# A change to a kernel

A Trainium2 kernel in Tile for eight cores. Each change is traced through the code before it is run; then its result is given, and at the end why.

## The inputs

From the reference program:

~~~python
kernel_name = 'mk_adj_resnorm_d4_adj_r2_63b20f'
~~~

The reference program's inputs, by name, type and shape, before any split over the cores:

~~~text
x: bfloat16 [64, 128, 128]
adj: bfloat16 [64, 128, 128]
L0_gnn_W: bfloat16 [128, 256]
L0_gnn_b: bfloat16 [128]
L1_gnn_W: bfloat16 [128, 128]
L1_gnn_a: bfloat16 [256]
L2_gnn_weight: bfloat16 [128, 128]
L2_gnn_bias: bfloat16 [128]
L3_gnn_W1: bfloat16 [256, 128]
L3_gnn_b1: bfloat16 [128]
L3_gnn_W2: bfloat16 [128, 128]
L3_gnn_b2: bfloat16 [128]
L3_gnn_gamma: bfloat16 [128]
L3_gnn_beta: bfloat16 [128]
~~~

## The kernel

This version passes the check below. Lines that stand in the diff are not repeated here, as marked.

~~~python
from concourse import mybir, bass
from concourse.masks import make_identity
BF = mybir.dt.bfloat16
F32 = mybir.dt.float32
AF = mybir.ActivationFunctionType
# ... lines 6 to 12 stand in the diff
    s = ("core_a", "core_b", "hbm")
    return {"x": (s, None, None), "adj": (s, None, None)}
def kernel(tc, ins, outs):
    nc = tc.nc
    V, S, G, T = nc.vector, nc.scalar, nc.gpsimd, nc.tensor
    out = outs[0]
# ... lines 19 to 32 stand in the diff
            return pp.tile(shape, dt, name="pre", tag="pre")
        S.preload_act_table_set("natural_log_exp_and_others")
        xs = cp.tile([128, NB, 128], BF, name="xs")
        adj = cp.tile([128, NB, 128], BF, name="adj")
        w0 = cp.tile([128, 256], BF, name="w0")
        b0r = cp.tile([1, 128], BF, name="b0r")
        w1 = cp.tile([128, 129], BF, name="w1")
        a_bc = cp.tile([128, 256], BF, name="a_bc")
        w2 = cp.tile([128, 128], BF, name="w2")
        b2l_bc = cp.tile([128, 128], BF, name="b2l_bc")
        w31 = cp.tile([128, 2, 128], BF, name="w31")
        w32 = cp.tile([128, 128], BF, name="w32")
        b31r = cp.tile([1, 128], BF, name="b31r")
        rows = cp.tile([128, 3, 128], BF, name="rows")
        cols = cp.tile([128, 2], BF, name="cols")
        D = nc.sync.dma_start
        def bc(ap, n):
            return ap.unsqueeze(0).broadcast_to([128, n])
        S.dma_start(out=w0[:], in_=ins["L0_gnn_W"][:, :])
        D(out=xs[:, 0:2, :], in_=ins["x"][0:2].rearrange("b n d -> n b d"))
        D(out=adj[:, 0:2, :], in_=ins["adj"][0:2].rearrange("b n d -> n b d"))
        D(out=b0r[:], in_=ins["L0_gnn_b"][:].unsqueeze(0))
        D(out=w1[:, 0:128], in_=ins["L1_gnn_W"][:, :])
        D(out=a_bc[:], in_=bc(ins["L1_gnn_a"][:], 256))
        D(out=w2[:], in_=ins["L2_gnn_weight"][:, :])
        D(out=b2l_bc[:], in_=bc(ins["L2_gnn_bias"][:], 128))
        D(out=xs[:, 2:NB, :], in_=ins["x"][2:NB].rearrange("b n d -> n b d"))
        D(out=adj[:, 2:NB, :], in_=ins["adj"][2:NB].rearrange("b n d -> n b d"))
        D(out=w31[:], in_=ins["L3_gnn_W1"][:, :].rearrange("(t h) k -> h t k", t=2))
        D(out=b31r[:], in_=ins["L3_gnn_b1"][:].unsqueeze(0))
        D(out=w32[:], in_=ins["L3_gnn_W2"][:, :])
        for k, nme in enumerate(["L3_gnn_b2", "L3_gnn_gamma", "L3_gnn_beta"]):
            D(out=rows[:, k, :], in_=bc(ins[nme][:], 128))
        with nc.allow_non_contiguous_dma(reason="bias columns"):
            D(out=cols[:, 0:1], in_=ins["L3_gnn_b1"][:].unsqueeze(1))
            D(out=cols[:, 1:2], in_=ins["L3_gnn_b2"][:].unsqueeze(1))
        ident = cp.tile([128, 128], BF, name="ident")
        make_identity(nc, ident[:])
        ones1 = cp.tile([1, 128], BF, name="ones1")
        V.memset(ones1[:], 1.0)
        onesd = cp.tile([128, 128], BF, name="onesd")
        V.memset(onesd[:], 1.0 / 128)
        epsc = cp.tile([128, 1], F32, name="epsc")
        V.memset(epsc[:], EPS)
        wab = cp.tile([128, 256], BF, name="wab")
        warep = cp.tile([128, 2, 128], BF, name="warep")
        w2c = cp.tile([128, 128], BF, name="w2c")
        w2g = cp.tile([128, 128], BF, name="w2g")
        b2cg = cp.tile([128, 128], BF, name="b2cg")
        b2col = cp.tile([128, 1], F32, name="b2col")
        nb1 = cp.tile([128, 1], F32, name="nb1")
        w2cT = cp.tile([128, 128], BF, name="w2cT")
        deg = cp.tile([128, NB], F32, name="deg")
        rdeg = cp.tile([128, NB], F32, name="rdeg")
        dis = cp.tile([128, NB], F32, name="dis")
        def setup_l0():
            p = psum([128, 2, 128], BF)
            T.transpose(p[:, 0, :], w0[:, 0:128], ident[:])
            T.transpose(p[:, 1, :], w0[:, 128:256], ident[:])
            S.copy(wab[:], p[:].rearrange("p a b -> p (a b)"))
        def setup_l1():
            tmpa = cp.tile([128, 2, 128], F32, name="tmpa")
            V.tensor_tensor(tmpa[:], w1[:, 0:128].unsqueeze(1).broadcast_to([128, 2, 128]),
                            a_bc[:].rearrange("p (t o) -> p t o", t=2), ALU.mult)
            wa = cp.tile([128, 2], F32, name="wa")
            V.reduce_sum(wa[:], tmpa[:], axis=X)
            V.tensor_copy(w1[:, 128:129], wa[:, 1:2])
            V.tensor_copy(warep[:], wa[:].unsqueeze(2).broadcast_to([128, 2, 128]))
        def setup_l3():
            mean2 = cp.tile([128, 2], F32, name="mean2")
            V.reduce_sum(mean2[:, 0:1], w32[:], axis=X)
            V.reduce_sum(mean2[:, 1:2], rows[:, 0, :], axis=X)
            V.tensor_scalar(mean2[:], mean2[:], 1.0 / 128, None, ALU.mult)
            V.tensor_scalar(w2c[:], w32[:], mean2[:, 0:1], None, ALU.subtract)
            V.scalar_tensor_tensor(w2g[:], w32[:], mean2[:, 0:1], rows[:, 1, :], ALU.subtract, ALU.mult)
            V.scalar_tensor_tensor(b2cg[:], rows[:, 0, :], mean2[:, 1:2], rows[:, 1, :], ALU.subtract, ALU.mult)
            V.tensor_scalar(b2col[:], cols[:, 1:2], mean2[:, 1:2], None, ALU.subtract)
            V.tensor_scalar(nb1[:], cols[:, 0:1], -1.0, None, ALU.mult)
            p = psum([128, 128], BF)
            T.transpose(p[:], w2c[:], ident[:])
            S.copy(w2cT[:], p[:])
        def setup_deg(sl):
            n = sl.stop - sl.start
            V.reduce_sum(deg[:, sl], adj[:, sl, :], axis=X)
            V.reciprocal(rdeg[:, sl], deg[:, sl])
        def setup_dis():
            d1 = cp.tile([128, NB], F32, name="d1")
            V.tensor_scalar(d1[:], deg[:], 1.0, None, ALU.add)
            z1 = cp.tile([128, NB], F32, name="z1")
            V.tensor_scalar(z1[:], d1[:], 0.0, None, ALU.is_equal)
            V.tensor_tensor(d1[:], d1[:], z1[:], ALU.add)
            S.activation(d1[:], d1[:], AF.Ln)
            S.activation(d1[:], d1[:], AF.Exp, scale=-0.5)
            V.tensor_scalar(z1[:], z1[:], -1.0, 1.0, ALU.mult, ALU.add)
            V.tensor_tensor(dis[:], d1[:], z1[:], ALU.mult)
        def ln_stats(r):
            st = wp.tile([128, 6], F32, name="st")
            V.bn_stats(st[:], r)
            mv = wp.tile([128, 2], F32, name="mv")
            V.bn_aggr(mv[:], st[:])
            return mv
        def ln_rstd(mv):
            rs = wp.tile([128, 1], F32, name="rs")
            S.activation(rs[:], mv[:, 1:2], AF.Ln, bias=epsc[:, 0:1])
            S.activation(rs[:], rs[:], AF.Exp, scale=-0.5)
            return rs
# ... lines 139 to 323 stand in the diff
            if is_p(c):
                V.tensor_scalar(mts[c][:], mts[c][:], 0.0, None, ALU.max)
                return
            d = st_[c // 8]
            q = c % 8
# ... lines 329 to 335 stand in the diff
            mT = mts[t // 2]
            hh = t % 2
            y = yp.tile([128, 8, 128], F32, name="y")
            T.matmul(y[:, 0:4, :].rearrange("p a b -> p (a b)")[:, 0:WARM], w2c[:], mT[:, hh * 8:hh * 8 + 4, :].rearrange("p a b -> p (a b)")[:, 0:WARM],
                     start=True, stop=True)
            for k in range(2):
                T.matmul(y[:, k * 4:(k + 1) * 4, :].rearrange("p a b -> p (a b)"), w2c[:],
                         mT[:, hh * 8 + k * 4:hh * 8 + (k + 1) * 4, :].rearrange("p a b -> p (a b)"), start=True, stop=True)
            return y
        def sq_half(t, y):
# ... lines 346 to 369 stand in the diff
            ve = d["ve"]
            S.activation(ve[:], ve[:], AF.Ln, bias=epsc[:, 0:1])
            S.activation(ve[:], ve[:], AF.Exp, scale=-0.5)
            w = kp.tile([128, 128], BF, name="w")
            G.tensor_tensor(w[:], ve[:], d["aT"], ALU.mult)
            d["w"] = w
        def f_chunk(f):
# ... lines 377 to 482 stand in the diff
~~~

## The check

Each version is built for the chip and then run in the instruction-level simulator with its race detector on. The run must end, and the outputs must be finite and agree with the reference within bounds. A version can fail by a data race, a semaphore race, a deadlock, NaN or inf, wrong values, a read of memory that it has not written, or a refusal by the build. The simulator fills memory that was never written with NaN and refuses most reads of bytes that still belong to an earlier tile. Tile gives a tile its slot at its first write; tiles of one tag take their slots in the order in which the code first writes them, while other ready work may be reordered; a deadlock over slots is found when the kernel is built.

## Change 1, to the kernel above

~~~diff
--- before.py
+++ after.py
@@ -6,7 +6,7 @@
 ALU = mybir.AluOpType
 X = mybir.AxisListType.X
 NB = 8
-PSET = (1, 3, 5, 7)
+PCH = frozenset(c for c in range(5, 64) if c % 2)
 WARM = 128
 EPS = 1e-5
 def input_shard_spec():
@@ -19,14 +19,14 @@
     from contextlib import ExitStack
     with ExitStack() as es:
         cp = es.enter_context(tc.tile_pool(name="const", bufs=1))
-        wp = es.enter_context(tc.tile_pool(name="work", bufs=3))
-        kp = es.enter_context(tc.tile_pool(name="keep", bufs=5))
+        wp = es.enter_context(tc.tile_pool(name="work", bufs=2))
+        kp = es.enter_context(tc.tile_pool(name="keep", bufs=4))
         bp = es.enter_context(tc.tile_pool(name="big", bufs=3))
-        mp = es.enter_context(tc.tile_pool(name="mt", bufs=5))
+        mp = es.enter_context(tc.tile_pool(name="mt", bufs=4))
         dp = es.enter_context(tc.tile_pool(name="dram", bufs=5, space=bass.MemoryType.DRAM))
         yp = es.enter_context(tc.tile_pool(name="yps", bufs=2, space=bass.MemoryType.PSUM))
         ap = es.enter_context(tc.tile_pool(name="aps", bufs=1, space=bass.MemoryType.PSUM))
-        pp = es.enter_context(tc.tile_pool(name="pps", bufs=2, space=bass.MemoryType.PSUM))
+        pp = es.enter_context(tc.tile_pool(name="pps", bufs=3, space=bass.MemoryType.PSUM))
         E = mybir.EngineType
         es.enter_context(tc.manual_schedule(engines={E.PE, E.Activation, E.DVE, E.Pool}))
         def psum(shape, dt=F32):
@@ -139,185 +139,221 @@
         def ln_apply(outap, r, mv, rs):
             V.tensor_scalar(outap, r, mv[:, 0:1], rs[:, 0:1], ALU.subtract, ALU.mult)
         st_ = {}
-        def prelude(b):
-            x = xs[:, b, :]
-            A = adj[:, b, :]
+        def pair_ln_stats(r, mv):
+            for j in range(2):
+                st = wp.tile([128, 6], F32, name="st")
+                V.bn_stats(st[:], r[:, j, :])
+                V.bn_aggr(mv[:, j, :], st[:])
+        def pair_rstd(mv):
+            rs = wp.tile([128, 2], F32, name="rs2")
+            S.activation(rs[:], mv[:, :, 1], AF.Ln, bias=epsc[:, 0:1])
+            S.activation(rs[:], rs[:], AF.Exp, scale=-0.5)
+            return rs
+        def pair_apply(o, r, mv, rs):
+            for j in range(2):
+                V.tensor_scalar(o[:, j, :], r[:, j, :], mv[:, j, 0:1], rs[:, j:j + 1], ALU.subtract, ALU.mult)
+        def wt(shape, name, dt=BF, tag=None):
+            return wp.tile(shape, dt, name=name, tag=tag or name)
+        def kt(shape, name, dt=BF):
+            return kp.tile(shape, dt, name=name)
+        def prelude(pr):
+            b0 = 2 * pr
+            bs = (b0, b0 + 1)
+            x = xs[:, b0:b0 + 2, :]
+            p = psum([128, 2, 2, 128], BF)
+            for j, b in enumerate(bs):
+                T.transpose(p[:, j, 0, :], xs[:, b, :], ident[:])
+                T.transpose(p[:, j, 1, :], adj[:, b, :], ident[:])
+            yield "E"
+            xaT = kt([128, 2, 2, 128], "xaT")
+            S.copy(xaT[:], p[:])
+            yield "P"
+            p = psum([128, 2, 256])
+            for j in range(2):
+                T.matmul(p[:, j, :], xaT[:, j, 0, :], wab[:], start=True, stop=False)
+                T.matmul(p[:, j, 0:128], ones1[:], b0r[:], start=False, stop=True)
+            yield "E"
+            pu = wt([128, 2, 256], "pu")
+            S.copy(pu[:], p[:])
+            yield "P"
+            p = psum([128, 2, 128])
+            for j, b in enumerate(bs):
+                T.matmul(p[:, j, :], adj[:, b, :], pu[:, j, 128:256], start=True, stop=True)
+            yield "E"
+            t = wt([128, 2, 128], "t")
+            for j, b in enumerate(bs):
+                V.scalar_tensor_tensor(t[:, j, :], p[:, j, :], rdeg[:, b:b + 1], pu[:, j, 0:128], ALU.mult, ALU.add)
+            r = wt([128, 2, 128], "r")
+            V.scalar_tensor_tensor(r[:], t[:], 0.0, x, ALU.max, ALU.add)
+            mv = wt([128, 2, 2], "mv2", F32)
+            pair_ln_stats(r, mv)
+            yield "E"
+            rs = pair_rstd(mv)
+            yield "E"
+            x1 = wt([128, 2, 128], "x1")
+            pair_apply(x1, r, mv, rs)
+            yield "P"
             p = psum([128, 2, 128], BF)
-            T.transpose(p[:, 0, :], x, ident[:])
-            T.transpose(p[:, 1, :], A, ident[:])
-            yield 1
-            xaT = kp.tile([128, 2, 128], BF, name="xaT")
-            S.copy(xaT[:], p[:])
-            xT, aT = xaT[:, 0, :], xaT[:, 1, :]
-            yield 1
-            p = psum([128, 256])
-            T.matmul(p[:], xT, wab[:], start=True, stop=False)
-            T.matmul(p[:, 0:128], ones1[:], b0r[:], start=False, stop=True)
-            yield 1
-            pu = wp.tile([128, 256], BF, name="pu")
-            S.copy(pu[:], p[:])
-            yield 1
-            p = psum([128, 128])
-            T.matmul(p[:], A, pu[:, 128:256], start=True, stop=True)
-            yield 1
-            t = wp.tile([128, 128], F32, name="t")
-            V.scalar_tensor_tensor(t[:], p[:], rdeg[:, b:b + 1], pu[:, 0:128], ALU.mult, ALU.add)
-            r = wp.tile([128, 128], F32, name="r")
-            V.scalar_tensor_tensor(r[:], t[:], 0.0, x, ALU.max, ALU.add)
-            mv = ln_stats(r[:])
-            yield 1
-            yield 1
-            rs = ln_rstd(mv)
-            yield 1
-            yield 1
-            x1 = wp.tile([128, 128], BF, name="x1")
-            ln_apply(x1[:], r[:], mv, rs)
-            yield 1
-            p = psum([128, 128], BF)
-            T.transpose(p[:], x1[:], ident[:])
-            yield 1
-            x1T = wp.tile([128, 128], BF, name="x1T")
+            for j in range(2):
+                T.transpose(p[:, j, :], x1[:, j, :], ident[:])
+            yield "E"
+            x1T = wt([128, 2, 128], "x1T", tag="xT")
             S.copy(x1T[:], p[:])
-            yield 1
-            p = psum([128, 385])
-            T.matmul(p[:, 0:128], warep[:, 0, :], x1T[:], start=True, stop=True)
-            T.matmul(p[:, 128:256], warep[:, 1, :], x1T[:], start=True, stop=True)
-            T.matmul(p[:, 256:385], x1T[:], w1[:], start=True, stop=True)
-            yield 1
-            nsm = wp.tile([128, 1], F32, name="nsm")
-            V.reduce_max(nsm[:], p[:, 128:256], axis=X)
-            sm = nsm[:, 0:1]
-            hx = wp.tile([128, 129], BF, name="hx")
-            G.memset(hx[:, 128:129], 1.0)
-            S.copy(hx[:, 0:128], p[:, 256:384])
-            yield 1
-            yield 1
-            pq = wp.tile([128, 2], F32, name="pq")
-            V.tensor_scalar(pq[:, 0:1], p[:, 384:385], sm, None, ALU.subtract)
-            V.tensor_scalar(pq[:, 1:2], pq[:, 0:1], 0.2, None, ALU.mult)
-            ab = wp.tile([128, 2, 128], F32, name="ab")
-            V.tensor_scalar(ab[:, 0, :], p[:, 0:128], sm, 0.0, ALU.add, ALU.min)
-            V.scalar_tensor_tensor(ab[:, 1, :], p[:, 0:128], sm, ab[:, 0, :], ALU.add, ALU.subtract, reverse1=True)
-            yield 1
-            yield 1
+            yield "P"
+            p = psum([128, 2, 2, 128])
+            for j in range(2):
+                T.matmul(p[:, j, 1, :], warep[:, 1, :], x1T[:, j, :], start=True, stop=True)
+                T.matmul(p[:, j, 0, :], warep[:, 0, :], x1T[:, j, :], start=True, stop=True)
+            ph = psum([128, 2, 129])
+            for j in range(2):
+                T.matmul(ph[:, j, :], x1T[:, j, :], w1[:], start=True, stop=True)
+            yield "E"
+            sm = wt([128, 2], "sm", F32)
+            V.reduce_max(sm[:], p[:, :, 1, :], axis=X)
+            s8 = wt([128, 2, 2], "s8", F32)
+            V.tensor_scalar(s8[:, 0, :], sm[:], 0.8, None, ALU.mult)
+            V.tensor_scalar(s8[:, 1, :], sm[:], -0.8, None, ALU.mult)
+            pq = wt([128, 2, 2], "pq", F32)
+            V.tensor_tensor(pq[:, 0, :], ph[:, :, 128], sm[:], ALU.subtract)
+            V.tensor_scalar(pq[:, 1, :], pq[:, 0, :], 0.2, None, ALU.mult)
+            hx = wt([128, 2, 129], "hx")
+            G.memset(hx[:, :, 128:129], 1.0)
+            S.copy(hx[:, :, 0:128], ph[:, :, 0:128])
+            yield "E"
+            AB = wt([128, 2, 2, 128], "AB")
             S.activation(pq[:], pq[:], AF.Exp)
-            AB = wp.tile([128, 2, 128], BF, name="AB")
-            S.activation(AB[:], ab[:], AF.Exp, scale=0.8)
-            yield 1
-            yield 1
-            ET = wp.tile([128, 128], BF, name="ET")
-            t1 = wp.tile([128, 128], BF, name="t1")
-            V.tensor_scalar(t1[:], AB[:, 1, :], pq[:, 1:2], None, ALU.mult)
-            V.scalar_tensor_tensor(ET[:], AB[:, 0, :], pq[:, 0:1], t1[:], ALU.mult, ALU.max)
-            yield 1
-            p = psum([128, 257])
-            T.matmul(p[:, 0:128], aT, hx[:, 0:128], start=True, stop=True)
-            T.matmul(p[:, 128:257], ET[:], hx[:], start=True, stop=True)
-            yield 1
-            aw = wp.tile([128, 128], F32, name="aw")
-            S.copy(aw[:], p[:, 0:128])
-            rd = wp.tile([128, 1], F32, name="rd")
-            V.reciprocal(rd[:], p[:, 256:257])
-            yield 1
-            yield 1
-            o = wp.tile([128, 128], F32, name="o")
-            V.scalar_tensor_tensor(o[:], p[:, 128:256], rd[:, 0:1], aw[:], ALU.mult, ALU.add)
-            r = wp.tile([128, 128], F32, name="r")
-            V.scalar_tensor_tensor(r[:], o[:], 0.2, o[:], ALU.mult, ALU.max)
-            r2 = wp.tile([128, 128], F32, name="r2")
-            V.tensor_tensor(r2[:], r[:], x1[:], ALU.add)
-            mv = ln_stats(r2[:])
-            yield 1
-            yield 1
-            rs = ln_rstd(mv)
-            yield 1
-            yield 1
-            x2 = wp.tile([128, 128], BF, name="x2")
-            ln_apply(x2[:], r2[:], mv, rs)
-            yield 1
-            p = psum([128, 128], BF)
-            T.transpose(p[:], x2[:], ident[:])
-            yield 1
-            x2T = wp.tile([128, 128], BF, name="x2T")
+            for j in range(2):
+                S.activation(AB[:, j, 0, :], p[:, j, 0, :], AF.Exp, scale=0.8, bias=s8[:, 0, j:j + 1])
+                S.activation(AB[:, j, 1, :], p[:, j, 0, :], AF.Exp, scale=-0.8, bias=s8[:, 1, j:j + 1])
+            yield "P"
+            p = psum([128, 2, 128])
+            for j in range(2):
+                T.matmul(p[:, j, :], xaT[:, j, 1, :], hx[:, j, 0:128], start=True, stop=True)
+            yield "E"
+            for j in range(2):
+                for h in range(2):
+                    V.tensor_scalar(AB[:, j, h, :], AB[:, j, h, :], 1.0, pq[:, h, j:j + 1], ALU.min, ALU.mult)
+            ET = wt([128, 2, 128], "ET")
+            V.tensor_tensor(ET[:], AB[:, :, 0, :], AB[:, :, 1, :], ALU.max)
+            aw = wt([128, 2, 128], "aw")
+            S.copy(aw[:], p[:])
+            yield "P"
+            p = psum([128, 2, 129])
+            for j in range(2):
+                T.matmul(p[:, j, :], ET[:, j, :], hx[:, j, :], start=True, stop=True)
+            yield "E"
+            rd = wt([128, 2], "rd", F32)
+            V.reciprocal(rd[:], p[:, :, 128])
+            o = wt([128, 2, 128], "o", tag="t")
+            for j in range(2):
+                V.scalar_tensor_tensor(o[:, j, :], p[:, j, 0:128], rd[:, j:j + 1], aw[:, j, :], ALU.mult, ALU.add)
+            r1 = wt([128, 2, 128], "r1")
+            V.scalar_tensor_tensor(r1[:], o[:], 0.2, o[:], ALU.mult, ALU.max)
+            r = wt([128, 2, 128], "r")
+            V.tensor_tensor(r[:], r1[:], x1[:], ALU.add)
+            mv = wt([128, 2, 2], "mv2", F32)
+            pair_ln_stats(r, mv)
+            yield "E"
+            rs = pair_rstd(mv)
+            yield "E"
+            x2 = wt([128, 2, 128], "x2")
+            pair_apply(x2, r, mv, rs)
+            yield "P"
+            p = psum([128, 2, 128], BF)
+            for j in range(2):
+                T.transpose(p[:, j, :], x2[:, j, :], ident[:])
+            xb = wt([128, 2, 128], "xb")
+            G.tensor_tensor(xb[:], x2[:], b2l_bc[:].unsqueeze(1).broadcast_to([128, 2, 128]), ALU.add)
+            yield "E"
+            x2T = wt([128, 2, 128], "x2T", tag="xT")
             S.copy(x2T[:], p[:])
-            xb = wp.tile([128, 128], F32, name="xb")
-            G.tensor_tensor(xb[:], x2[:], b2l_bc[:], ALU.add)
-            yield 1
-            p = psum([128, 128])
-            T.matmul(p[:], x2T[:], w2[:], start=True, stop=True)
-            yield 1
-            s = wp.tile([128, 128], BF, name="s")
-            S.activation(s[:], p[:], AF.Copy, scale=dis[:, b:b + 1])
-            yield 1
-            p = psum([128, 128])
-            T.matmul(p[:], aT, s[:], start=True, stop=False)
-            T.matmul(p[:], ident[:], s[:], start=False, stop=True)
-            yield 1
-            r = wp.tile([128, 128], F32, name="r")
-            V.scalar_tensor_tensor(r[:], p[:], dis[:, b:b + 1], xb[:], ALU.mult, ALU.add)
-            mv = ln_stats(r[:])
-            yield 1
-            yield 1
-            rs = ln_rstd(mv)
-            yield 1
-            yield 1
-            x3 = kp.tile([128, 128], BF, name="x3")
-            ln_apply(x3[:], r[:], mv, rs)
-            yield 1
-            p = psum([128, 128], BF)
-            T.transpose(p[:], x3[:], ident[:])
-            yield 1
-            x3T = wp.tile([128, 128], BF, name="x3T")
+            yield "P"
+            p = psum([128, 2, 128])
+            for j in range(2):
+                T.matmul(p[:, j, :], x2T[:, j, :], w2[:], start=True, stop=True)
+            yield "E"
+            s = wt([128, 2, 128], "s", tag="ET")
+            for j, b in enumerate(bs):
+                S.activation(s[:, j, :], p[:, j, :], AF.Copy, scale=dis[:, b:b + 1])
+            yield "P"
+            p = psum([128, 2, 128])
+            for j in range(2):
+                T.matmul(p[:, j, :], xaT[:, j, 1, :], s[:, j, :], start=True, stop=False)
+                T.matmul(p[:, j, :], ident[:], s[:, j, :], start=False, stop=True)
+            yield "E"
+            r = wt([128, 2, 128], "r")
+            for j, b in enumerate(bs):
+                V.scalar_tensor_tensor(r[:, j, :], p[:, j, :], dis[:, b:b + 1], xb[:, j, :], ALU.mult, ALU.add)
+            mv = wt([128, 2, 2], "mv2", F32)
+            pair_ln_stats(r, mv)
+            yield "E"
+            rs = pair_rstd(mv)
+            yield "E"
+            x3 = kt([128, 2, 128], "x3")
+            pair_apply(x3, r, mv, rs)
+            yield "P"
+            p = psum([128, 2, 128], BF)
+            for j in range(2):
+                T.transpose(p[:, j, :], x3[:, j, :], ident[:])
+            yield "E"
+            x3T = wt([128, 2, 128], "x3T", tag="xT")
             S.copy(x3T[:], p[:])
-            yield 1
-            pq = psum([128, 4, 128])
-            p, p2 = pq[:, 0:2, :], pq[:, 2:4, :]
-            T.matmul(p.rearrange("p a b -> p (a b)"), x3T[:], w31[:].rearrange("p a b -> p (a b)"), start=True, stop=False)
-            T.matmul(p[:, 0, :], ones1[:], b31r[:], start=False, stop=True)
-            T.matmul(p2[:, 0, :], w31[:, 0, :], x3T[:], start=True, stop=True)
-            T.matmul(p2[:, 1, :], w31[:, 1, :], x3T[:], start=True, stop=True)
-            yield 1
-            uh = kp.tile([128, 2, 128], BF, name="uh")
-            S.copy(uh[:], p)
-            ud = dp.tile([128, 128], BF, name="ud")
-            D(out=ud[:], in_=uh[:, 0, :])
+            yield "P"
+            p = psum([128, 2, 2, 128])
+            T.matmul(p[:, 0, :, :], w31[:, 0, :], x3T[:], start=True, stop=True)
+            T.matmul(p[:, 1, :, :], w31[:, 1, :], x3T[:], start=True, stop=True)
+            ph = psum([128, 2, 2, 128])
+            for j in range(2):
+                T.matmul(ph[:, j, :, :], x3T[:, j, :], w31[:], start=True, stop=False)
+                T.matmul(ph[:, j, 0, :], ones1[:], b31r[:], start=False, stop=True)
+            yield "E"
+            nu = kt([128, 2, 128, 2], "nu")
+            S.activation(nu[:], p[:, 0, :, :].unsqueeze(3).broadcast_to([128, 2, 128, 2]), AF.Identity, scale=-1.0, bias=nb1[:, 0:1])
+            hjT = kt([128, 2, 128], "hjT")
+            V.tensor_copy(hjT[:], p[:, 1, :, :])
+            uh = kt([128, 2, 2, 128], "uh")
+            S.copy(uh[:], ph[:])
+            ud = dp.tile([128, 2, 128], BF, name="ud")
+            D(out=ud[:], in_=uh[:, :, 0, :])
+            nhj = kt([128, 2, 128], "nhj")
+            G.tensor_scalar(nhj[:], uh[:, :, 1, :], -1.0, None, ALU.mult)
+            yield "P"
+            p = psum([128, 2, 128])
+            T.matmul(p[:], w2c[:], nu[:, :, :, 0], start=True, stop=True)
+            yield "E"
+            cT = wt([128, 2, 128], "cT")
+            S.activation(cT[:], p[:], AF.Identity, scale=-1.0, bias=b2col[:, 0:1])
+            c2 = kt([128, 2, 128], "c2")
+            V.tensor_tensor(c2[:], cT[:], cT[:], ALU.mult)
+            for j, b in enumerate(bs):
+                for q in range(8):
+                    if is_p(b * 8 + q):
+                        G.memset(c2[:, j, q * 16:(q + 1) * 16], 0.0)
+            yield "P"
+            p = psum([128, 2, 128])
+            T.matmul(p[:], w2cT[:], cT[:], start=True, stop=True)
+            yield "E"
+            g2 = kt([128, 2, 128], "g2")
+            S.mul(g2[:], p[:], 2.0 / 128)
+            for j, b in enumerate(bs):
+                st_[b] = dict(x3=x3[:, j, :], aT=xaT[:, j, 1, :], hj=uh[:, j, 1, :], nhj=nhj[:, j, :], ud=ud[:, j, :],
+                              nu=nu[:, j, :, :], hjT=hjT[:, j, :], c2=c2[:, j, :], g2=g2[:, j, :])
+        def mf_load(b):
+            d = st_[b]
             mf = bp.tile([128, 128, 128], BF, name="mf")
-            for h in range(4):
-                D(out=mf[:, h * 32:(h + 1) * 32, :],
-                  in_=ud[h * 32:(h + 1) * 32, :].unsqueeze(0).broadcast_to([128, 32, 128]))
-            nhj = kp.tile([128, 128], BF, name="nhj")
-            G.tensor_scalar(nhj[:], uh[:, 1, :], -1.0, None, ALU.mult)
-            nu = kp.tile([128, 128, 2], BF, name="nu")
-            S.activation(nu[:], p2[:, 0, :].unsqueeze(2).broadcast_to([128, 128, 2]), AF.Identity, scale=-1.0, bias=nb1[:, 0:1])
-            hjT = kp.tile([128, 128], BF, name="hjT")
-            S.copy(hjT[:], p2[:, 1, :])
-            yield 1
-            p = psum([128, 128])
-            T.matmul(p[:], w2c[:], nu[:, :, 0], start=True, stop=True)
-            yield 1
-            cT = wp.tile([128, 128], BF, name="cT")
-            S.activation(cT[:], p[:], AF.Identity, scale=-1.0, bias=b2col[:, 0:1])
-            c2 = kp.tile([128, 128], BF, name="c2")
-            G.tensor_tensor(c2[:], cT[:], cT[:], ALU.mult)
-            for q in PSET:
-                G.memset(c2[:, q * 16:(q + 1) * 16], 0.0)
-            yield 1
-            p = psum([128, 128])
-            T.matmul(p[:], w2cT[:], cT[:], start=True, stop=True)
-            yield 1
-            g2 = kp.tile([128, 128], BF, name="g2")
-            S.mul(g2[:], p[:], 2.0 / 128)
-            st_[b] = dict(x3=x3, aT=aT, uh=uh, nhj=nhj, mf=mf, nu=nu, hjT=hjT, c2=c2, g2=g2)
-            yield 1
+            for h in range(2):
+                D(out=mf[:, h * 64:(h + 1) * 64, :],
+                  in_=d["ud"][h * 64:(h + 1) * 64, :].unsqueeze(0).broadcast_to([128, 64, 128]))
+            d["mf"] = mf
         mts, sqs = {}, {}
         def is_p(c):
-            return c % 8 in PSET
+            return c in PCH
         def p_chunk(c):
             d = st_[c // 8]
             q = c % 8
-            mT = mp.tile([128, 16, 128], BF, name="mT")
+            mT = mp.tile([128, 16, 128], BF, name="mTp")
             G.tensor_tensor(
-                mT[:], d["hjT"][:].unsqueeze(1).broadcast_to([128, 16, 128]),
+                mT[:], d["hjT"].unsqueeze(1).broadcast_to([128, 16, 128]),
                 d["nu"][:, q * 16:(q + 1) * 16, 0:1].broadcast_to([128, 16, 128]), ALU.subtract)
             mts[c] = mT
         def a_chunk(c):
@@ -329,7 +365,7 @@
             mT = mp.tile([128, 16, 128], BF, name="mT")
             V.tensor_tensor(
                 mT[:].rearrange("p i (j t) -> p i j t", t=2),
-                d["hjT"][:].rearrange("p (j t) -> p j t", t=2).unsqueeze(1).broadcast_to([128, 16, 64, 2]),
+                d["hjT"].rearrange("p (j t) -> p j t", t=2).unsqueeze(1).broadcast_to([128, 16, 64, 2]),
                 d["nu"][:, q * 16:(q + 1) * 16, :].unsqueeze(2).broadcast_to([128, 16, 64, 2]), ALU.max)
             mts[c] = mT
         def b_half(t):
@@ -346,24 +382,23 @@
             sq = mp.tile([128, 8, 128], BF, name="sq")
             S.activation(sq[:], y[:], AF.Square, bias=b2col[:, 0:1] if is_p(t // 2) else 0.0)
             sqs[t] = sq
+        acc = ap.tile([128, 4, 128], F32, name="acc")
         def d_half(t):
             b, hc = divmod(t, 16)
             d = st_[b]
-            if hc == 0:
-                d["var"] = ap.tile([128, 128], F32, name="var")
-                T.matmul(d["var"][:], onesd[:], d["c2"][:], start=True, stop=False)
-            var = d["var"]
+            var = acc[:, b % 2, :]
             mT, sq = mts[t // 2], sqs.pop(t)
+            T.matmul(var[:, hc * 8:hc * 8 + 8], onesd[:], d["c2"][:, hc * 8:hc * 8 + 8], start=True, stop=False)
             for k in range(0 if is_p(t // 2) else 8):
                 i = hc * 8 + k
                 T.matmul(var[:, i:i + 1], mT[:, (t % 2) * 8 + k, :], d["g2"][:, i:i + 1], start=False, stop=False)
             for k in range(8):
                 i = hc * 8 + k
-                T.matmul(var[:, i:i + 1], sq[:, k, :], onesd[:, 0:1], start=False, stop=(i == 127))
+                T.matmul(var[:, i:i + 1], sq[:, k, :], onesd[:, 0:1], start=False, stop=(k == 7))
         def w_1(b):
             d = st_[b]
             ve = wp.tile([128, 128], F32, name="ve")
-            V.tensor_scalar(ve[:], d["var"][:], 0.0, None, ALU.max)
+            V.tensor_scalar(ve[:], acc[:, b % 2, :], 0.0, None, ALU.max)
             d["ve"] = ve
         def w_2(b):
             d = st_[b]
@@ -377,106 +412,111 @@
             d = st_[f // 8]
             q = f % 8
             sl = d["mf"][:, q * 16:(q + 1) * 16, :]
-            V.tensor_tensor(sl, sl, d["nhj"][:].unsqueeze(1).broadcast_to([128, 16, 128]), ALU.max)
+            V.tensor_tensor(sl, sl, d["nhj"].unsqueeze(1).broadcast_to([128, 16, 128]), ALU.max)
         def g_chunk(b, q):
             d = st_[b]
             w, mf = d["w"], d["mf"]
-            if q == 0:
-                d["z"] = ap.tile([128, 128], F32, name="z")
-                T.matmul(d["z"][:], d["uh"][:, 1, :], w[:], start=True, stop=False)
+            z = acc[:, 2 + b % 2, :]
+            T.matmul(z[:, q * 16:(q + 1) * 16], d["hj"], w[:, q * 16:(q + 1) * 16], start=True, stop=False)
             for k in range(16):
                 i = q * 16 + k
-                T.matmul(d["z"][:, i:i + 1], mf[:, i, :], w[:, i:i + 1], start=False, stop=(i == 127))
+                T.matmul(z[:, i:i + 1], mf[:, i, :], w[:, i:i + 1], start=False, stop=(k == 15))
         def final(b, ev, cc):
             d = st_[b]
-            yield 1
             zT = wp.tile([128, 128], BF, name="zT")
-            S.copy(zT[:], d["z"][:])
-            yield 1
+            S.copy(zT[:], acc[:, 2 + b % 2, :])
+            yield "P"
             p = psum([128, 128])
             T.matmul(p[:], zT[:], w2g[:], start=True, stop=False)
             T.matmul(p[:], d["w"][:], b2cg[:], start=False, stop=False)
             T.matmul(p[:], d["aT"], rows[:, 2, :], start=False, stop=True)
-            yield 1
-            r = wp.tile([128, 128], F32, name="r")
-            V.tensor_tensor(r[:], p[:], d["x3"][:], ALU.add)
+            yield "E"
+            r = wp.tile([128, 128], BF, name="rf")
+            V.tensor_tensor(r[:], p[:], d["x3"], ALU.add)
             mv = ln_stats(r[:])
-            yield 1
-            yield 1
+            yield "E"
             rs = ln_rstd(mv)
-            yield 1
-            yield 1
+            yield "E"
             x4 = kp.tile([128, 128], BF, name="x4")
             ln_apply(x4[:], r[:], mv, rs)
             cc.remote_dma_broadcast_einops(ev[:], x4[:], remote_sem=cc.sems[b], repeat="R p f -> S p R f")
             cc.wait_inc(cc.sems[b], 16, acquire=[ev[:]])
-            (D if b % 2 else S.dma_start)(out=out[:, :, :].rearrange("(r b) n d -> b n r d", b=NB)[b], in_=ev[:])
-            yield 1
-        LOOK = 2
-        gens = [prelude(k) for k in range(LOOK)]
-        ph = 0
-        alive = True
+            D(out=out[:, :, :].rearrange("(r b) n d -> b n r d", b=NB)[b], in_=ev[:])
+        class Runner:
+            def __init__(self, gen, kind, at):
+                self.gen, self.kind, self.at, self.steps = gen, kind, at, 0
+            def step(self, kind, t):
+                if self.kind != kind or t < self.at:
+                    return
+                self.steps += 1
+                self.kind = next(self.gen, None)
+                self.at = t + 2 if kind == "P" else (t if self.kind == "P" else t + 1)
+        live = [Runner(prelude(0), "P", 0)]
         setup_l0()
-        while alive:
-            alive = False
-            for gn in gens:
-                if next(gn, None) is not None:
-                    alive = True
-            if ph == 0:
+        n = 0
+        while live[0].kind is not None:
+            for kind in "PE":
+                for rn in live:
+                    if rn.kind == kind:
+                        rn.step(kind, 10 ** 6)
+                        rn.at = 0
+            if n == 0:
                 setup_deg(slice(0, 2))
-            if ph == 3:
                 setup_l1()
-            if ph == 11:
+            if n == 3:
                 setup_deg(slice(2, NB))
                 setup_dis()
-            if ph == 19:
+                live.append(Runner(prelude(1), "P", 0))
+            if n == 8:
                 setup_l3()
-            ph += 1
+            n += 1
+        live = live[1:]
         ftime = {}
         for f in range(64):
-            ftime.setdefault(int(11 + f * 116 / 63), []).append(f)
+            ftime.setdefault(int(13 + f * 114 / 63), []).append(f)
         evs = [cp.tile([128, 8, 128], BF, name=f"ev{b}") for b in range(NB)]
         with tc.collective(replica_groups=[list(range(8))], shared_outs=[e[:] for e in evs], sems=NB) as cc:
-            live = []
-            for c in (0, 1, 2):
+            mf_load(0)
+            for c in range(5):
                 if is_p(c):
                     p_chunk(c)
             a_chunk(0)
+            a_chunk(1)
             yb = yp.tile([128, 8, 128], F32, name="y")
             for k in range(16):
                 T.matmul(yb[:, 0:4, :].rearrange("p a b -> p (a b)"), ident[:], xs[:, 0:4, :].rearrange("p a b -> p (a b)"), start=True, stop=True)
             ys = {0: b_half(0)}
             t = 0
-            while t < 16 * NB + 15 or live:
-                nl = []
-                for gn in live:
-                    if next(gn, None) is not None:
-                        nl.append(gn)
-                live = nl
-                if t >= 18 and (t - 18) % 16 == 0 and (t - 18) // 16 < NB:
-                    w_1((t - 18) // 16)
-                if t >= 19 and (t - 19) % 16 == 0 and (t - 19) // 16 < NB:
-                    w_2((t - 19) // 16)
-                if t % 2 == 0 and t // 2 + 3 < 64 and is_p(t // 2 + 3):
-                    p_chunk(t // 2 + 3)
-                if t % 2 == 0 and t // 2 + 1 < 64:
-                    a_chunk(t // 2 + 1)
+            while t < 16 * NB + 20 or live:
+                if (t + 14) % 16 == 0 and (t + 14) // 16 < NB:
+                    mf_load((t + 14) // 16)
+                if t % 2 == 0 and t // 2 + 5 < 64 and is_p(t // 2 + 5):
+                    p_chunk(t // 2 + 5)
+                if t % 2 == 0 and t // 2 + 2 < 64:
+                    a_chunk(t // 2 + 2)
                 if t < 128:
                     sq_half(t, ys.pop(t))
+                for rn in live:
+                    rn.step("E", t)
+                if t >= 20 and (t - 20) % 16 == 0 and (t - 20) // 16 < NB:
+                    w_1((t - 20) // 16)
+                if t >= 21 and (t - 21) % 16 == 0 and (t - 21) // 16 < NB:
+                    w_2((t - 21) // 16)
                 if t + 1 < 128:
                     ys[t + 1] = b_half(t + 1)
-                b, q = divmod(t - 22, 16)
+                b, q = divmod(t - 24, 16)
                 if 0 <= b < NB and q < 8:
                     g_chunk(b, q)
-                if 0 <= t - 2 < 128:
-                    d_half(t - 2)
+                if 0 <= t - 3 < 128:
+                    d_half(t - 3)
                 for f in ftime.get(t, ()):
                     f_chunk(f)
-                if t % 16 == 0 and t // 16 + LOOK < NB:
-                    live.append(prelude(t // 16 + LOOK))
-                if t >= 29 and (t - 29) % 16 == 0 and (t - 29) // 16 < NB:
-                    b = (t - 29) // 16
-                    live.append(final(b, evs[b], cc))
-                for gn in live:
-                    next(gn, None)
+                if t in (14, 46):
+                    live.append(Runner(prelude((t - 14) // 32 + 2), "P", t))
+                if t >= 31 and (t - 31) % 16 == 0 and (t - 31) // 16 < NB:
+                    b = (t - 31) // 16
+                    live.append(Runner(final(b, evs[b], cc), "E", t + 1))
+                for rn in live:
+                    rn.step("P", t)
+                live = [rn for rn in live if rn.kind is not None]
                 t += 1
~~~

### Trace

1. Hunks in order.
 - `PSET` becomes the set `PCH` (odd chunks from 5).
 - Pools: work 2, keep 4, mt 4, pps 3.
 - `prelude` handles a pair of batches with two-wide tiles and yields "P" or "E". `mf_load` is split out.
 - Pool-built chunks get their own tag `mTp`.
 - One PSUM tile `acc` [128,4,128] F32 replaces `var` and `z`. `d_half` and `g_chunk` open a group per slice.
 - `Runner` schedules the steps, and the main loop's offsets move. Every output DMA goes out through `D`.

2. PSUM space. `y` is 4096 B in 2 slots, so 4 banks. `acc` is 4·128·4 = 2048 B, one bank. `pre` has 3 slots. The largest `pre` tiles, [128,2,256] and [128,2,2,128] F32, are exactly 2048 B. Total 8 banks.

3. SBUF comes close to the limit, so it is added in bytes, padded to 32.
 - big 3·32768 = 98304.
 - mt 4·(4096+4096+2048) = 40960.
 - `evs` 16384.
 - keep 4·(1024+512+1024+512+1024+512+512+512+256+256) = 24576.
 - const about 12160: xs and adj 4096, weights, rows and columns 3904, the rest 4160.
 - work: pu and AB 2048; t, r, x1, xT, ET, aw, r1, x2, xb, cT, ve 11·512 = 5632; hx 544; zT and rf 512; nine small tiles 288. That is 9024, twice 18048.
 - Sum 210432. The Trainium skill's SBUF page leaves about 208 KiB = 212992 on trn2. It fits by about 2.5 KiB.

4. Does `acc` in one bank break accumulation? The PSUM page says a first matmul clears the bits of the whole 2 KiB bank, without touching data. `d_half` issues `start=True` on 8 columns, then its own adds to those columns, ending at `stop=(k == 7)`. `g_chunk` does the same for 16. No group is open across a call, and TensorE writes land in issue order. A later clear removes only bits of finished sums, so the values survive.

5. Lifetime in `acc`. `d_half(16b+15)` runs at t=16b+18 and `w_1(b)` reads at 16b+20. Batch b+2 returns to that quarter at 16b+35. z(b) is written at 16b+24..31 and copied at 16b+32; b+2 writes at 16b+56. DVE or ACT reading while PE writes another quarter is a same-bank pair within one tensor, which Tile serializes.

6. `Runner` in setup. Pair 0 runs p/ph at n=6, AB at n=7, c2 at n=19, g2 at n=20, then ends. Pair 1 joins for n=4 and has done x3 at n=20, with "P" next. `live[1:]` keeps it. `setup_l1` (n=0) precedes `warep` at n=6. `setup_dis` (n=3) precedes `dis` at n=13. `setup_l3` (n=8) precedes `nb1` at n=18. Every read has its writer.

7. Main loop. Pair 1 goes P at t=0,2,4,6 and ends at 8. Pair 2 starts at 14 and ends at 49. `mf_load(4)` comes at t=50 and `p_chunk(33)` at 56. Pair 3 runs 46 to 81, with `mf_load(6)` at 82 and `p_chunk(49)` at 88. `st_[b]` is therefore set, by one trip in the tightest case.

8. Can `pre` run out? At n=6 pair 0 holds p and ph and pair 1 one: 3. At n=18 it is the same. At t=48 pair 2's last p (read at 49), pair 3's p and `final(1)`'s p make 3. All readers of older tiles stand before the next allocation, so the slots suffice.

9. Work tags with 2 slots. `r` is live n=2–4, 9–11, 14–16 for pair 0 and 6–8, 13–15, 18–20 for pair 1: at most two. `x1` lives n=4–9 and 8–13. `xT` and `ET` sharing is read by the next P step. Pairs 2 and 3 overlap only at t=46–49. In keep, pair tiles number 4 for 4 slots.

10. Tag `mT`. `a_chunk(4)` at t=4 is the fifth tile and needs chunk 0, last read by `d_half(1)` at the end of the same trip. Does PE's path to that line need later DVE work? `b_half(5)` uses chunk 2 (written at t=0) and the y slot freed by `sq_half(3)`. `d_half(1)` uses sq(1) and pair 0's c2 and g2. None follows `a_chunk(4)` on DVE, so DVE merely stalls. From chunk 6 on, the free slot is earlier: chunk 6 at t=8 needs chunk 1, read at t=6.

11. `mTp`: chunk c is written at 2c−10 and last read at 2c+4; chunk c+8 is written at 2c+6. `sq`: t+4 against `d_half` at t+3. `mf`: load 3 at t=34 follows `g_chunk(0,7)` at 31. `f_chunk(63)` is at t=127 and its g at 143; `f_chunk(56)` at 114 follows load 7 at 98.

12. Arithmetic of the attention. The old code took exp(0.8·min(s,0)) and exp(−0.8·max(s,0)); the new takes exp(±0.8·s) with `ALU.min` 1. These are equal, as exp is monotone. `s8[:, 0]` and `[:, 1]` carry the matching signs, and `pq[:, h, j]` matches the writes. An infinity would need 0.8·|s| above 88, unlikely after a layer norm; the input scale is not shown. bf16 `r`, `aw` and `xb` add rounding of one part in a few hundred, renormalised at each layer.

13. Legality. No DVE line takes two PSUM tensors, and Pool ops touch SBUF only. fp32 matmul outputs stay in a bank. `c2` is zeroed per `is_p(b * 8 + q)`, the same test as in `sq_half` and `d_half`, so chunks 1 and 3 follow the other form consistently.

14. Output DMAs all on SP: could a store awaiting peers hold back a needed load? Store b waits for peers' `final(b)`, which needs only loads traced before it (load 3 at t=34 for b=0, store at 36). No cycle among the cores.

15. Nothing found fails. The riskiest new access is the shared `acc` bank, closed by the per-call groups ending in `stop=(k == 7)` and `stop=(k == 15)`. The remaining doubts are the 2.5 KiB SBUF margin and bf16 error. The forecast is a pass.

Verdict before the run: it passes the check (chance of passing: 75 in 100).

### Result

The version passed the check.

## Why change 1 passed

A near version deadlocked:

~~~text
concourse.bass_interp.DeadlockException: Deadlock detected!
Tile xaT_2095 (needed by I-2096, InstTensorCopy from kernel.py::169) is waiting for a slot of tag 'xaT' (without tag= or offset=, a tile's tag is its name) of pool 'keep' (bufs=3); all of that tag's slots are held by xaT_186, xaT_240, xaT_945.
Tile mT_2201 (needed by I-2202, InstTensorTensor from kernel.py::355) is waiting for a slot of tag 'mT' (without tag= or offset=, a tile's tag is its name) of pool 'mt' (bufs=6); all of that tag's slots are held by mT_1730, mT_1732, mT_1901, mT_1903, mT_2089, mT_2091.
[cut]
~~~

From that version to this one (the hunks that bear on the fault; 10 others are left out):

~~~diff
--- before.py
+++ after.py
@@ -21,7 +21,7 @@
         cp = es.enter_context(tc.tile_pool(name="const", bufs=1))
         wp = es.enter_context(tc.tile_pool(name="work", bufs=2))
-        kp = es.enter_context(tc.tile_pool(name="keep", bufs=3))
+        kp = es.enter_context(tc.tile_pool(name="keep", bufs=4))
         bp = es.enter_context(tc.tile_pool(name="big", bufs=3))
-        mp = es.enter_context(tc.tile_pool(name="mt", bufs=6))
+        mp = es.enter_context(tc.tile_pool(name="mt", bufs=4))
         dp = es.enter_context(tc.tile_pool(name="dram", bufs=5, space=bass.MemoryType.DRAM))
         yp = es.enter_context(tc.tile_pool(name="yps", bufs=2, space=bass.MemoryType.PSUM))
@@ -352,5 +352,5 @@
             d = st_[c // 8]
             q = c % 8
-            mT = mp.tile([128, 16, 128], BF, name="mT")
+            mT = mp.tile([128, 16, 128], BF, name="mTp")
             G.tensor_tensor(
                 mT[:], d["hjT"].unsqueeze(1).broadcast_to([128, 16, 128]),
~~~

The tightest place is trip `t == 48`. Pair 3's `prelude`, started at 46, runs its "E" step `S.copy(xaT[:], p[:])`. `final(1)` stands later in `live`, so its `S.copy(zT[:], acc[:, 2 + b % 2, :])` follows on the same scalar engine, whose instructions `manual_schedule` keeps in the written order. Only after `zT` comes the matmul on `d["aT"]`, the last read of pair 0's `xaT`.

With `bufs=3` in `keep`, the copy into the fourth `xaT` waits for that matmul, the matmul waits for `zT`, and `zT` is queued behind the copy. The message fits: `xaT_2095` waits while `xaT_186`, `xaT_240` and `xaT_945`, likely pairs 0, 1 and 2, hold all three slots. The deciding rule comes from the code's issue order and the message: a slot is not free until its last reader, and no engine may wait on work queued behind it.

`kp = es.enter_context(tc.tile_pool(name="keep", bufs=4))` gives each of the four pairs its own slot, so this wait never arises. The `mT_2201` wait is likely a knock-on, since a stalled scalar engine starves the matmuls that free `mT`. `name="mTp"` also parts the Pool tiles from the vector ones. No run with either change alone is shown.

On a chip. No chip run of this version is shown, and a pass in the simulator leaves that open.

The trace in hindsight. The forecast was right. Step 9 decided it with "In keep, pair tiles number 4 for 4 slots", which closes the near version's fault, but in one clause: the scalar-queue order at `t == 48` was not traced, though step 8 counted PSUM slots in that very trip. Step 15 named `acc` as riskiest instead. Step 11 is false where it has an `mTp` tile of chunk c "last read at 2c+4": for a Pool chunk `range(0 if is_p(t // 2) else 8)` is empty, so `d_half` never reads `mT` and the last read is `b_half(2c+1)` at t=2c. The slip only made its slot count stricter. The recount agrees: 210432 bytes of about 208 KiB, pair 2 ending at 49, pair 3 at 81. The pass settles the SBUF margin and the bf16 error for the test's inputs. Step 12's infinity bound rested on an input scale not printed.

To carry over. When staggered work keeps tiles for a late reader, find the trip where the next tile of that tag is first written. Check that, where no slot of the tag is free, no step leading to the old tile's last read is queued behind that write on the same engine.
